# A change to a kernel

A Trainium2 kernel in raw Bass. Each change is traced through the code before it is run; then its result is given, and at the end why.

## The inputs

The reference program's inputs, by name, type and shape:

~~~text
x: float32 [3125, 32]
src: int32 [53125]
dst: int32 [53125]
edge_type_86: int32 [53125]
edge_weight: float32 [53125]
L0_gnn_weight: float32 [16, 32, 32]
L0_gnn_w_comp: float32 [86, 16]
L0_gnn_self_loop_weight: float32 [32, 32]
L0_gnn_A1_w: float32 [32, 32]
L0_gnn_A1_b: float32 [32]
L0_gnn_A2_w: float32 [32, 32]
L0_gnn_A2_b: float32 [32]
L0_gnn_rel_emb: float32 [86, 32]
~~~

## The kernel

This version passes the check below. Parts that the changes do not touch are left out, as marked.

~~~python
from contextlib import ExitStack
import numpy as np
import concourse.bass as bass
import concourse.mybir as mybir
from concourse.alu_op_type import AluOpType as ALU
F32 = mybir.dt.float32
BF16 = mybir.dt.bfloat16
I32 = mybir.dt.int32
U32 = mybir.dt.uint32
ACT = mybir.ActivationFunctionType
AX = mybir.AxisListType.X
P = 128
D = 32
NB = 16
EPS = 1e-5
SLOTS = 25
HALF = 13
HS = 2 * HALF
GC = 4
KT = NB * D // P
BPT = P // D
KEY = 4096
RECIP, SHIFT = 5243, 17
VW = HALF * D
MW = VW + HALF
LW = D + 1
SRCW = P + D
TABW = 3 * D
def graph_kernel(nc, x, src, dst, etype, weight, bases, w_comp, self_w, a1_w, a1_b, a2_w, a2_b, rel_emb, out):
    N, E, R = x.shape[0], src.shape[0], w_comp.shape[0]
    ROWS = N // SLOTS
    PAD = N
    assert N == ROWS * SLOTS and ROWS < P and MW == HALF * LW
    CH = -(-E // (P * GC)) * GC
    GROUPS = CH // GC
    NBLK = 4
    BR = CH // NBLK
    FULL = E // P
    TAIL = E - FULL * P
    LASTROWS = FULL - (NBLK - 1) * BR
    assert CH == BR * NBLK and LASTROWS == BR - 1 and GROUPS % 2 == 0
    NT = -(-SLOTS // 4)
    SQ = 5
    QS = SLOTS // SQ
    src_tab = nc.dram_tensor("src_tab", [P * SLOTS, SRCW], F32).ap()
    dst_tab = nc.dram_tensor("dst_tab", [P * SLOTS, D], F32).ap()
    self_tab = nc.dram_tensor("self_tab", [P * SLOTS, D], F32).ap()
    x1_tab = nc.dram_tensor("x1_tab", [P * SLOTS, LW], F32).ap()
    chunk_tab = nc.dram_tensor("chunk_tab", [CH, 2 * P], F32).ap()
    type_tab = nc.dram_tensor("type_tab", [CH, P], BF16).ap()
    ctx = ExitStack()
    with ctx:
        def sb(name, shape, dt=F32):
            return ctx.enter_context(nc.sbuf_tensor(name, shape, dt))
        def sem(name):
            return ctx.enter_context(nc.semaphore(name))
        def need(eng, s, n):
            if not (isinstance(n, int) and n <= 0):
                eng.wait_ge(s, n)
        ident_i = sb("ident_i", [P, P], I32)
        ident = sb("ident", [P, P])
# ... lines 62 to 91 left out
        comp_p = sb("comp_p", [R, 3, NB], BF16)
        base_w = sb("base_w", [P, KT, D])
        a_raw = sb("a_raw", [P, 2, D])
        prod_w = sb("prod_w", [P, 4, TABW])
# ... lines 96 to 100 left out
        types_b = [sb(f"types_b{i}", [R, GC * P], BF16) for i in range(2)]
        type_hot = [sb(f"type_hot{i}", [R, GC * P], BF16) for i in range(2)]
        gx = [sb(f"gx{i}", [P, GC, SRCW]) for i in range(2)]
        gy = [sb(f"gy{i}", [P, GC, D]) for i in range(2)]
        compT = [sb(f"compT{i}", [3 * NB, GC * P], BF16) for i in range(2)]
        xsT = [sb(f"xsT{i}", [P, GC * P]) for i in range(2)]
        z_rows = sb("z_rows", [P, SLOTS * 2 * P])
        z = [z_rows[:, i * KT * GC * P:(i + 1) * KT * GC * P].rearrange("p (k e) -> p k e", k=KT) for i in range(2)]
        rows = z_rows[:, :].rearrange("p (s e) -> p s e", s=SLOTS)
        yr = [sb(f"yr{i}", [P, GC, D]) for i in range(2)]
        prod = [sb(f"prod{i}", [P, GC, D]) for i in range(2)]
        score = [sb(f"score{i}", [P, GC]) for i in range(2)]
        score_r = [sb(f"score_r{i}", [P, GC]) for i in range(2)]
        att = [sb(f"att{i}", [P, GC]) for i in range(2)]
        att_lo = [sb(f"att_lo{i}", [P, GC, HALF]) for i in range(2)]
        row_hot = [sb(f"row_hot{i}", [P, GC, 2 * P]) for i in range(2)]
        spread = [sb(f"spread{i}", [P, GC, MW]) for i in range(2)]
        counts = sb("counts", [P, CH * HS])
        src_rows = counts[:, 0:SLOTS * SRCW].rearrange("p (s c) -> p s c", c=SRCW)
        before = sb("before", [P, 2, CH])
        last_f = sb("last_f", [P, SLOTS])
# ... lines 122 to 135 left out
        x1 = sb("x1", [P, SLOTS, LW])
        y_out = sb("y_out", [P, SLOTS, D])
        dst_stage = [sb(f"dst_stage{i}", [P, GC], U32) for i in range(2)]
        g1 = [sb(f"g1{i}", [P, GC, LW]) for i in range(2)]
        slot_hot = [sb(f"slot_hot{i}", [P, GC, HALF]) for i in range(2)]
        acc = ctx.enter_context(nc.psum_tensor("acc", [P, 2, 512], F32))
        rep_ps = ctx.enter_context(nc.psum_tensor("rep_ps", [P, 2, 512], F32))
        comp_ps = ctx.enter_context(nc.psum_tensor("comp_ps", [P, 512], F32))
        xs_ps = ctx.enter_context(nc.psum_tensor("xs_ps", [P, 512], F32))
        msg_ps = ctx.enter_context(nc.psum_tensor("msg_ps", [P, 2, GC, D], F32))
        rel_ps = ctx.enter_context(nc.psum_tensor("rel_ps", [P, 2, GC, D], F32))
        pool_const = sem("pool_const")
        dve_const = sem("dve_const")
        pads_set = sem("pads_set")
        idx_loaded = sem("idx_loaded")
        wgt_loaded = sem("wgt_loaded")
        x_loaded = sem("x_loaded")
        par_loaded = sem("par_loaded")
        small_loaded = sem("small_loaded")
        base_loaded = sem("base_loaded")
# ... lines 156 to 172 left out
        turns = sem("turns")
        gathered = [sem(f"gathered{i}") for i in range(2)]
        comp_ready = sem("comp_ready")
        comp_copied = sem("comp_copied")
        xs_ready = sem("xs_ready")
        xs_copied = sem("xs_copied")
        rel_ready = sem("rel_ready")
        rep_ready = sem("rep_ready")
        z_ready = sem("z_ready")
        msg_ready = sem("msg_ready")
        yr_ready = sem("yr_ready")
        prod_ready = sem("prod_ready")
        score_ready = sem("score_ready")
        relu_ready = sem("relu_ready")
        att_ready = sem("att_ready")
        lo_ready = sem("lo_ready")
        att_lo_ready = sem("att_lo_ready")
        hot_ready = sem("hot_ready")
        spread_ready = sem("spread_ready")
        scattered = sem("scattered")
        counted = sem("counted")
        last_ready = sem("last_ready")
# ... lines 195 to 203 left out
        staged1 = sem("staged1")
        gathered1 = [sem(f"gathered1{i}") for i in range(2)]
        slot_ready1 = sem("slot_ready1")
        hot_ready1 = sem("hot_ready1")
        spread_ready1 = sem("spread_ready1")
        scattered1 = sem("scattered1")
        out_ready = sem("out_ready")
        out_stored = sem("out_stored")
        block = ctx.enter_context(nc.Block())
        def group_loop(first, last, step):
            def run(eng):
                t = first
                end = first + (last - first) // 2 * 2
                with eng.Fori(0, (end - first) // 2) as i:
                    for b in range(2):
                        step(2 * i + (first + b), (first + b) % 2)
                for t in range(end, last):
                    step(t, t % 2)
            return run
        @block.sync
        def _(sp):
            nblk = "(b r) e -> r b e"
            def load_edges(tile, ap, s):
                full = ap[0:(NBLK - 1) * BR * P].rearrange("(b r e) -> r b e", r=BR, e=P)
                sp.dma_start(tile[:, 0:NBLK - 1, :], full).then_inc(s, 16)
                rest = ap[(NBLK - 1) * BR * P:FULL * P].rearrange("(r e) -> r e", e=P)
                sp.dma_start(tile[0:LASTROWS, NBLK - 1, :], rest).then_inc(s, 16)
                sp.dma_start(tile[LASTROWS:BR, NBLK - 1, 0:TAIL],
                             ap[FULL * P:E].rearrange("(r e) -> r e", r=1)).then_inc(s, 16)
            sp.wait_ge(pads_set, 6)
            sp.dma_start(x_sb[0:ROWS, :, :], x.rearrange("(r s) f -> r s f", s=SLOTS)).then_inc(x_loaded, 16)
            load_edges(src_n, src, idx_loaded)
            load_edges(dst_n, dst, idx_loaded)
            load_edges(typ_n, etype, idx_loaded)
            load_edges(wgt_n, weight, wgt_loaded)
            for q in range(4):
                rs = slice(q * D, (q + 1) * D)
                sp.dma_start(a_raw[rs, 0, :], a1_w).then_inc(par_loaded, 16)
                sp.dma_start(a_raw[rs, 1, :], a2_w).then_inc(par_loaded, 16)
                sp.dma_start(prod_w[rs, q, 2 * D:3 * D], self_w).then_inc(par_loaded, 16)
            sp.dma_start(bias_t[:, 0, :], a1_b.rearrange("(r f) -> r f", r=1).to_broadcast([P, D])).then_inc(par_loaded, 16)
            sp.dma_start(bias_t[:, 1, :], a2_b.rearrange("(r f) -> r f", r=1).to_broadcast([P, D])).then_inc(par_loaded, 16)
            sp.dma_start(small_raw[:, 0:D], rel_emb).then_inc(small_loaded, 16)
            sp.dma_start(small_raw[:, D:D + NB], w_comp).then_inc(small_loaded, 16)
            sp.dma_start(base_w[:, :, :], bases.rearrange("b i o -> (b i) o").rearrange("(k m) o -> m k o", k=KT)
                         ).then_inc(base_loaded, 16)
            sp.wait_ge(typ_ready, 1)
            sp.dma_start(type_tab.rearrange(nblk, b=NBLK), typ_nb[:, :, :]).then_inc(types_stored, 16)
            sp.wait_ge(tab_ready, BPT + 3 * NT)
            for tab, tile, s in ((src_tab, src_rows, src_stored), (dst_tab, dst_rows, dst_stored),
                                 (self_tab, self_rows, self_stored)):
                sp.dma_start(tab.rearrange("(r s) f -> r (s f)", s=SLOTS),
                             tile[:, :, :].rearrange("p s f -> p (s f)")).then_inc(s, 16)
            sp.wait_ge(nat_ready, 2)
            sp.dma_start(chunk_tab.rearrange(nblk, b=NBLK), chunk_n[:, :, :]).then_inc(chunk_stored, 16)
            sp.wait_ge(types_stored, 16)
            def load_types(t, b):
                need(sp, type_hot_ready, t - 1)
                sp.dma_start(types_b[b][:, :],
                             type_tab[bass.ds(t * GC, GC), :].rearrange("(a c) e -> a (c e)", a=1).to_broadcast([R, GC * P])
                             ).then_inc(types_loaded[b], 16)
            load_types(0, 0)
            load_types(1, 1)
            group_loop(2, GROUPS, load_types)(sp)
            sp.wait_ge(x1_ready, 1)
            sp.dma_start(x1_tab.rearrange("(r s) f -> r (s f)", s=SLOTS),
                         x1[:, :, :].rearrange("p s f -> p (s f)")).then_inc(x1_stored, 16)
            sp.wait_ge(out_ready, 1)
            sp.dma_start(out.rearrange("(r s) f -> r (s f)", s=SLOTS),
                         y_out[0:ROWS, :, :].rearrange("p s f -> p (s f)")).then_inc(out_stored, 16)
            for s in (types_stored, chunk_stored, src_stored, dst_stored, self_stored, x1_stored, out_stored):
                sp.wait_ge(s, 16)
        @block.gpsimd
        def _(pool):
            g = nc.gpsimd
            small = dict(allow_small_or_imprecise_dtypes=True)
            g.iota(ident_i[:, :], [[1, P]], base=0, channel_multiplier=-1).then_inc(pool_const, 1)
            g.iota(rep_i[:, :, :], [[1, NB], [0, D]], base=0, channel_multiplier=-1).then_inc(pool_const, 1)
            g.iota(iota_k[:, :], [[1, 2 * P]], base=0, channel_multiplier=0, **small).then_inc(pool_const, 1)
            g.iota(iota_lo[:, :], [[1, HALF]], base=0, channel_multiplier=0, **small).then_inc(pool_const, 1)
            g.iota(type_id[:, :], [[0, 1]], base=0, channel_multiplier=1, **small).then_inc(pool_const, 1)
            g.iota(node_id[:, :], [[1, SLOTS]], base=0, channel_multiplier=SLOTS, **small).then_inc(pool_const, 1)
            g.iota(pos_key[:, :], [[KEY, P]], base=0, channel_multiplier=0, **small).then_inc(pool_const, 1)
            pool.wait_ge(src_stored, 16)
            pool.wait_ge(dst_stored, 16)
            pool.wait_ge(idx_ready, 1)
            def gather_group(t, b, done):
                need(pool, gathered[b], done)
                g.tensor_copy(stage[b][:, :, :], idx_all[:, :, bass.ds(t * GC, GC)]).then_inc(staged, 1)
                need(pool, score_ready, t - 1)
                need(pool, xs_ready, t - 1)
                pool.wait_ge(staged, t + 1)
                pool.sem_inc(turns, 1)
                for j in range(GC):
                    g.indirect_dma_start(gx[b][:, j, :], None, src_tab,
                                         bass.IndirectOffsetOnAxis(stage[b][:, 0, j:j + 1], 0)).then_inc(gathered[b], 16)
                    g.indirect_dma_start(gy[b][:, j, :], None, dst_tab,
                                         bass.IndirectOffsetOnAxis(stage[b][:, 1, j:j + 1], 0)).then_inc(gathered[b], 16)
            gather_group(0, 0, 0)
            gather_group(1, 1, 0)
            with pool.Fori(1, GROUPS // 2) as i:
                for b in range(2):
                    gather_group(2 * i + b, b, i * (32 * GC))
            pool.wait_ge(chunk_stored, 16)
            pool.wait_ge(self_stored, 16)
            pool.wait_ge(last_ready, 1)
            for s in range(SLOTS):
                g.indirect_dma_start(rows[:, s, :], None, chunk_tab,
                                     bass.IndirectOffsetOnAxis(last_chunk[:, s:s + 1], 0)).then_inc(rows_in[s // SQ], 16)
            for s in range(SLOTS):
                if s % SQ == 0:
                    pool.wait_ge(last_src_ready, s // SQ + 1)
                g.indirect_dma_start(curr[:, s, :], None, self_tab,
                                     bass.IndirectOffsetOnAxis(last_src[:, s:s + 1], 0)).then_inc(curr_in, 16)
            pool.wait_ge(x1_stored, 16)
            def gather_group1(t, b, done):
                need(pool, gathered1[b], done)
                g.tensor_copy(dst_stage[b][:, :], idx_all[:, 1, bass.ds(t * GC, GC)]).then_inc(staged1, 1)
                need(pool, spread_ready1, (t - 1) * GC)
                pool.wait_ge(staged1, t + 1)
                pool.sem_inc(turns, 1)
                for j in range(GC):
                    g.indirect_dma_start(g1[b][:, j, :], None, x1_tab,
                                         bass.IndirectOffsetOnAxis(dst_stage[b][:, j:j + 1], 0)).then_inc(gathered1[b], 16)
            gather_group1(0, 0, 0)
            gather_group1(1, 1, 0)
            with pool.Fori(1, GROUPS // 2) as i:
                for b in range(2):
                    gather_group1(2 * i + b, b, i * (16 * GC))
        @block.tensor
        def _(pe):
            te = nc.tensor
            pe.wait_ge(dve_const, 1)
            pe.wait_ge(nat_ready, 2)
            pe.wait_ge(wgt_loaded, 48)
            for ps, tile in ((acc[:, 0, :], src_nf[:, :, :]), (acc[:, 1, :], chunk_n[:, :, 0:P]),
                             (comp_ps[:, :], wgt_n[:, :, :])):
                for b in range(NBLK):
                    m = te.transpose(ps[:, b * BR:(b + 1) * BR], tile[:, b, :], ident[0:BR, 0:BR])
                m.then_inc(prep_pe, 1)
            pe.wait_ge(x_loaded, 16)
            pe.wait_ge(weights_ready, 1)
            for j in range(NT):
                ns = min(4, SLOTS - 4 * j)
                if j >= 2:
                    pe.wait_ge(xT_copied, j - 1)
                te.transpose(xs_ps[0:ns * D, (j % 2) * P:(j % 2) * P + P],
                             x_sb[:, 4 * j:4 * j + ns, :].rearrange("p s f -> p (s f)"), ident[:, :]
                             ).then_inc(prep_pe, 1)
                pe.wait_ge(xT_copied, j + 1)
                if j >= 2:
                    pe.wait_ge(tab_ready, BPT + 3 * (j - 1))
                te.matmul(rep_ps[:, j % 2, 0:ns * TABW], xT[0:ns * D, j, :],
                          prod_w[0:ns * D, 0:ns, :].rearrange("p s c -> p (s c)"),
                          start=True, stop=True).then_inc(prep_pe, 1)
            pe.wait_ge(idx_ready, 1)
            for h in range(2):
                m = te.matmul(acc[:, h, 0:MW], zeros[:, :], zrow[:, 0:MW], start=True, stop=True)
            m.then_inc(acc_cleared, 1)
            pe.wait_ge(tab_ready, BPT + 3 * NT)
            pe.wait_ge(parts_ready, 1)
            pe.wait_ge(base_loaded, 16)
            def lookups(t, b, got):
                pe.wait_ge(type_hot_ready, t + 1)
                need(pe, comp_copied, t)
                te.matmul(comp_ps[0:3 * NB, :], comp_p[:, :, :].rearrange("r a c -> r (a c)"), type_hot[b][:, :],
                          start=True, stop=True).then_inc(comp_ready, 1)
                need(pe, xs_copied, t)
                pe.wait_ge(gathered[b], got)
                for j in range(GC):
                    m = te.transpose(xs_ps[:, j * P:(j + 1) * P], gx[b][:, j, 0:P], ident[:, :])
                m.then_inc(xs_ready, 1)
                need(pe, yr_ready, t - 1)
                for j in range(GC):
                    for a in range(3):
                        m = te.matmul(rel_ps[:, b, j, :], type_hot[b][:, j * P:(j + 1) * P], rel_p[:, a, :],
                                      start=(a == 0), stop=(a == 2))
                m.then_inc(rel_ready, 1)
            def repeat_comp(t, b, k):
                if k == 0:
                    pe.wait_ge(comp_copied, t + 1)
                need(pe, z_ready, t * KT + k - 1)
                te.matmul(rep_ps[:, k % 2, :], rep[:, k * P:(k + 1) * P], compT[b][:, :],
                          start=True, stop=True).then_inc(rep_ready, 1)
            def scatter(t, b, j):
                if j == 0:
                    pe.wait_ge(hot_ready, t + 1)
                pe.wait_ge(spread_ready, t * GC + j + 1)
                need(pe, counted, t * GC + j)
                for h in range(2):
                    m = te.matmul(acc[:, h, 0:MW], row_hot[b][:, j, h * P:(h + 1) * P], spread[b][:, j, :],
                                  start=False, stop=True, skip_group_check=True)
                m.then_inc(scattered, 1)
            def messages(t, b):
                pe.wait_ge(z_ready, (t + 1) * KT)
                for j in range(GC):
                    for k in range(KT):
                        m = te.matmul(msg_ps[:, b, j, :], z[b][:, k, j * P:(j + 1) * P], base_w[:, k, :],
                                      start=(k == 0), stop=(k == KT - 1))
                m.then_inc(msg_ready, 1)
            lookups(0, 0, 32 * GC)
            for k in range(KT):
                repeat_comp(0, 0, k)
            messages(0, 0)
            lookups(1, 1, 32 * GC)
            def slot(t, b, got):
                repeat_comp(t, b, 0)
                repeat_comp(t, b, 1)
                scatter(t - 1, 1 - b, 0)
                repeat_comp(t, b, 2)
                scatter(t - 1, 1 - b, 1)
                repeat_comp(t, b, 3)
                scatter(t - 1, 1 - b, 2)
                scatter(t - 1, 1 - b, 3)
                messages(t, b)
                if got is not None:
                    lookups(t + 1, 1 - b, got)
            with pe.Fori(0, GROUPS // 2 - 1) as i:
                slot(2 * i + 1, 1, (i + 2) * (32 * GC))
                slot(2 * i + 2, 0, (i + 2) * (32 * GC))
            slot(GROUPS - 1, 1, None)
            for j in range(GC):
                scatter(GROUPS - 1, 1, j)
            pe.wait_ge(acc_read, 1)
            pe.wait_ge(counted, CH)
            for h in range(2):
                m = te.matmul(acc[:, h, 0:MW], zeros[:, :], zrow[:, 0:MW], start=True, stop=True)
            m.then_inc(acc_cleared, 1)
            def scatter1(t, b):
                pe.wait_ge(hot_ready1, t + 1)
                for j in range(GC):
                    pe.wait_ge(spread_ready1, t * GC + (j + 1))
                    for h in range(2):
                        m = te.matmul(acc[:, h, 0:MW], row_hot[b][:, j, h * P:(h + 1) * P], spread[b][:, j, :],
                                      start=False, stop=True, skip_group_check=True)
                    m.then_inc(scattered1, 1)
            with pe.Fori(0, GROUPS // 2) as i:
                for b in range(2):
                    scatter1(2 * i + b, b)
        @block.scalar
        def _(act):
            sc = nc.scalar
            def copy_lookups(t, b):
                act.wait_ge(comp_ready, t + 1)
                need(act, rep_ready, (t - 1) * KT)
                sc.activation(compT[b][:, :], comp_ps[0:3 * NB, :], ACT.Copy).then_inc(comp_copied, 1)
                act.wait_ge(xs_ready, t + 1)
                need(act, z_ready, (t - 1) * KT)
                sc.activation(xsT[b][:, :], xs_ps[:, :], ACT.Copy).then_inc(xs_copied, 1)
            def count(t, j):
                c = t * GC + j
                act.wait_ge(scattered, c + 1)
                sc.activation(counts[:, bass.ds(c * HS, HS)].rearrange("p (h l) -> p h l", h=2),
                              acc[:, :, VW:MW], ACT.Copy).then_inc(counted, 1)
            def attention(t, b):
                act.wait_ge(score_ready, t + 1)
                sc.activation(score_r[b][:, :], score[b][:, :], ACT.Relu, scale=float(D) ** -0.5).then_inc(relu_ready, 1)
                act.wait_ge(relu_ready, t + 1)
                sc.activation(att[b][:, :], score_r[b][:, :], ACT.Tanh).then_inc(att_ready, 1)
            copy_lookups(0, 0)
            attention(0, 0)
            copy_lookups(1, 1)
            def slot(t, b, more):
                count(t - 1, 0)
                attention(t, b)
                count(t - 1, 1)
                count(t - 1, 2)
                count(t - 1, 3)
                if more:
                    copy_lookups(t + 1, 1 - b)
            with act.Fori(0, GROUPS // 2 - 1) as i:
                slot(2 * i + 1, 1, True)
                slot(2 * i + 2, 0, True)
            slot(GROUPS - 1, 1, False)
            for j in range(GC):
                count(GROUPS - 1, j)
            for n in range(2):
                act.wait_ge(var_ready, n + 1)
                sc.activation(std[:, :], var[:, :], ACT.Sqrt, bias=eps_t[:, 0:1], scale=1.0 / D).then_inc(std_ready, 1)
        @block.vector
        def _(ve):
            v = nc.vector
            done = [0]
            def link(ins):
                done[0] += 1
                ins.then_inc(dve, 1)
                ve.wait_ge(dve, done[0])
            def slots_b(ap, n=D):
                return ap.unsqueeze(2).to_broadcast([P, ap.shape[1], n])
            v.memset(src_n[:, NBLK - 1, :], PAD).then_inc(pads_set, 1)
            v.memset(dst_n[:, NBLK - 1, :], PAD).then_inc(pads_set, 1)
# ... lines 495 to 502 left out
            ve.wait_ge(pool_const, 7)
            v.tensor_scalar(ident[:, :], ident_i[:, :], 0.0, None, ALU.is_equal).then_inc(dve_const, 1)
            link(v.tensor_scalar(rep_i[:, :, :], rep_i[:, :, :], NB - 1, None, ALU.bitwise_and))
            link(v.tensor_scalar(rep[:, :], rep_i[:, :, :].rearrange("p b f -> p (b f)"), 0.0, None, ALU.is_equal))
# ... lines 507 to 510 left out
            v.tensor_tensor(chunk_n[:, :, P:2 * P], src_nf[:, :, :],
                            pos_key[0:BR, :].unsqueeze(1).to_broadcast([BR, NBLK, P]), ALU.add).then_inc(nat_ready, 1)
            ve.wait_ge(par_loaded, 14 * 16)
            for q in range(4):
# ... lines 515 to 521 left out
            for j in range(NT):
# ... lines 523 to 528 left out
                bias = [bias_t[:, a, :].unsqueeze(1).to_broadcast([P, ns, D]) for a in range(2)]
                v.tensor_tensor(src_rows[:, s, P:SRCW], got[:, :, 0:D], bias[0], ALU.add).then_inc(tab_ready, 1)
                v.tensor_tensor(dst_rows[:, s, :], got[:, :, D:2 * D], bias[1], ALU.add).then_inc(tab_ready, 1)
                v.tensor_copy(self_rows[:, s, :], got[:, :, 2 * D:3 * D]).then_inc(tab_ready, 1)
            ve.wait_ge(prep_pe, 3)
            for a in range(2):
# ... lines 535 to 542 left out
            link(v.scalar_tensor_tensor(k_all[:, :, :], half_f[:, :, :], float(P), row_f[:, :, :], ALU.mult, ALU.add))
            link(v.scalar_tensor_tensor(lo_all[:, :, :], half_f[:, :, :], -float(HALF), slot_f[:, :, :],
                                        ALU.mult, ALU.add))
            v.memset(has_in[:, :], 0.0).then_inc(idx_ready, 1)
            ve.wait_ge(small_loaded, 32)
# ... lines 548 to 554 left out
            v.memset(last_f[:, :], 0.0).then_inc(parts_ready, 1)
            def type_one_hot(t, b, got):
                ve.wait_ge(types_loaded[b], got)
                need(ve, rel_ready, t - 1)
                v.tensor_scalar(type_hot[b][:, :], types_b[b][:, :], type_id[0:R, 0:1], None,
                                ALU.is_equal).then_inc(type_hot_ready, 1)
            def times_x(t, b, k):
                ve.wait_ge(rep_ready, t * KT + (k + 1))
                if k == 0:
                    ve.wait_ge(xs_copied, t + 1)
                    need(ve, msg_ready, t - 1)
                v.tensor_tensor(z[b][:, k, :], rep_ps[:, k % 2, :], xsT[b][:, :], ALU.mult).then_inc(z_ready, 1)
            def one_hots(t, b, a, hot, lo, hot_sem, lo_sem):
                c = bass.ds(t * GC, GC)
                v.tensor_tensor(lo, iota_lo[:, :].unsqueeze(1).to_broadcast([P, GC, HALF]),
                                lo_all[:, a, c].unsqueeze(2).to_broadcast([P, GC, HALF]),
                                ALU.is_equal).then_inc(lo_sem, 1)
                v.tensor_tensor(hot, iota_k[:, :].unsqueeze(1).to_broadcast([P, GC, 2 * P]),
                                k_all[:, a, c].unsqueeze(2).to_broadcast([P, GC, 2 * P]),
                                ALU.is_equal).then_inc(hot_sem, 1)
            def spread_msg(t, b, j):
                if j == 0:
                    ve.wait_ge(msg_ready, t + 1)
                    ve.wait_ge(att_lo_ready, t + 1)
                v.tensor_tensor(spread[b][:, j, 0:VW].rearrange("p (l f) -> p l f", f=D),
                                att_lo[b][:, j, :].unsqueeze(2).to_broadcast([P, HALF, D]),
                                msg_ps[:, b, j, :].unsqueeze(1).to_broadcast([P, HALF, D]),
                                ALU.mult).then_inc(spread_ready, 1)
            def slot(t, b, got, first=False):
                if not first:
                    spread_msg(t - 1, 1 - b, 0)
                times_x(t, b, 0)
                ve.wait_ge(rel_ready, t + 1)
                v.tensor_tensor(yr[b][:, :, :], rel_ps[:, b, :, :], gy[b][:, :, :], ALU.add).then_inc(yr_ready, 1)
                if not first:
                    spread_msg(t - 1, 1 - b, 1)
                ve.wait_ge(yr_ready, t + 1)
                v.tensor_tensor(prod[b][:, :, :], yr[b][:, :, :], gx[b][:, :, P:SRCW], ALU.mult).then_inc(prod_ready, 1)
                times_x(t, b, 1)
                ve.wait_ge(prod_ready, t + 1)
                need(ve, att_ready, t - 1)
                v.tensor_reduce(score[b][:, :], prod[b][:, :, :], AX, ALU.add).then_inc(score_ready, 1)
                if not first:
                    spread_msg(t - 1, 1 - b, 2)
                times_x(t, b, 2)
                need(ve, scattered, (t - 1) * GC)
                one_hots(t, b, 1, row_hot[b][:, :, :], spread[b][:, :, VW:MW], hot_ready, lo_ready)
                if not first:
                    spread_msg(t - 1, 1 - b, 3)
                times_x(t, b, 3)
                if got is not None:
                    type_one_hot(t + 1, 1 - b, got)
                ve.wait_ge(att_ready, t + 1)
                ve.wait_ge(lo_ready, t + 1)
                v.tensor_tensor(att_lo[b][:, :, :], spread[b][:, :, VW:MW],
                                att[b][:, :].unsqueeze(2).to_broadcast([P, GC, HALF]), ALU.mult).then_inc(att_lo_ready, 1)
            type_one_hot(0, 0, 16)
            ve.wait_ge(gathered[0], 32 * GC)
            slot(0, 0, 16, first=True)
            with ve.Fori(0, GROUPS // 2 - 1) as i:
                ve.wait_ge(gathered[1], (i + 1) * (32 * GC))
                slot(2 * i + 1, 1, i * 16 + 32)
                ve.wait_ge(gathered[0], (i + 2) * (32 * GC))
                slot(2 * i + 2, 0, i * 16 + 32)
            ve.wait_ge(gathered[1], (GROUPS // 2) * (32 * GC))
            slot(GROUPS - 1, 1, None)
            for j in range(GC):
                spread_msg(GROUPS - 1, 1, j)
            ve.wait_ge(counted, CH)
            cnt = counts[:, :].rearrange("p (c s) -> p s c", s=HS)
            for s in range(SLOTS):
                link(v.tensor_scalar(before[:, s % 2, :], cnt[:, s, :], counts[:, (CH - 1) * HS + s:(CH - 1) * HS + s + 1],
                                     0.0, ALU.is_lt, ALU.add, accum_out=last_f[:, s:s + 1]))
            v.tensor_copy(last_chunk[:, :], last_f[:, :]).then_inc(last_ready, 1)
            ve.wait_ge(scattered, CH)
            v.tensor_scalar(has_in[:, :], counts[:, (CH - 1) * HS:(CH - 1) * HS + SLOTS], 0.0, None, ALU.is_gt)
            v.tensor_copy(h0[:, 0:HALF, :], acc[:, 0, 0:VW].rearrange("p (l f) -> p l f", f=D))
            link(v.tensor_copy(h0[:, HALF:SLOTS, :],
                               acc[:, 1, 0:(SLOTS - HALF) * D].rearrange("p (l f) -> p l f", f=D)))
            v.memset(score[0][:, :], 0.0).then_inc(acc_read, 1)
            for q in range(QS):
                ss = slice(q * SQ, (q + 1) * SQ)
                ve.wait_ge(rows_in[q], 16 * SQ)
                for s in range(q * SQ, (q + 1) * SQ):
                    m = v.scalar_tensor_tensor(keyed[:, s, :], rows[:, s, 0:P], node_id[:, s:s + 1], rows[:, s, P:2 * P],
                                               ALU.is_equal, ALU.mult)
                link(m)
                link(v.tensor_reduce(key_f[:, ss], keyed[:, ss, :], AX, ALU.max))
                link(v.tensor_copy(key_u[:, ss], key_f[:, ss]))
                v.tensor_scalar(last_src[:, ss], key_u[:, ss], KEY - 1, None, ALU.bitwise_and).then_inc(last_src_ready, 1)
            def layer_norm(h, o, n):
                link(v.tensor_reduce(mean[:, :], h[:, :, :], AX, ALU.add))
                link(v.tensor_scalar(mean[:, :], mean[:, :], 1.0 / D, None, ALU.mult))
                link(v.tensor_tensor(cen[:, :, :], h[:, :, :], slots_b(mean[:, :]), ALU.subtract))
                link(v.tensor_tensor(sq[:, :, :], cen[:, :, :], cen[:, :, :], ALU.mult))
                v.tensor_reduce(var[:, :], sq[:, :, :], AX, ALU.add).then_inc(var_ready, 1)
                ve.wait_ge(std_ready, n)
                link(v.reciprocal(rstd[:, :], std[:, :]))
                link(v.tensor_tensor(o, cen[:, :, :], slots_b(rstd[:, :]), ALU.mult))
# ... lines 654 to 657 left out
            layer_norm(h1, x1[:, :, 0:D], 1)
            v.memset(score[0][:, :], 0.0).then_inc(x1_ready, 1)
            def spread1(t, b, got, reuse):
                if reuse:
                    ve.wait_ge(scattered1, (t - 1) * GC)
# ... lines 663 to 665 left out
                v.tensor_tensor(att_lo[b][:, :, :], slot_hot[b][:, :, :],
                                w_all[:, c].unsqueeze(2).to_broadcast([P, GC, HALF]), ALU.mult).then_inc(att_lo_ready, 1)
                ve.wait_ge(att_lo_ready, t + (GROUPS + 1))
                ve.wait_ge(gathered1[b], got)
                for j in range(GC):
                    v.tensor_tensor(spread[b][:, j, :].rearrange("p (l f) -> p l f", f=LW),
                                    att_lo[b][:, j, :].unsqueeze(2).to_broadcast([P, HALF, LW]),
                                    g1[b][:, j, :].unsqueeze(1).to_broadcast([P, HALF, LW]),
                                    ALU.mult).then_inc(spread_ready1, 1)
            spread1(0, 0, 16 * GC, False)
            spread1(1, 1, 16 * GC, False)
# ... lines 677 to 686 left out
            layer_norm(h0, y_out[:, :, :], 2)
            v.memset(score[0][:, :], 0.0).then_inc(out_ready, 1)
_INS = ["x", "src", "dst", "edge_type_86", "edge_weight", "L0_gnn_weight", "L0_gnn_w_comp", "L0_gnn_self_loop_weight",
        "L0_gnn_A1_w", "L0_gnn_A1_b", "L0_gnn_A2_w", "L0_gnn_A2_b", "L0_gnn_rel_emb"]
def kernel(**inputs):
# ... lines 692 to 697 left out
    for name in _INS:
        a = _np.ascontiguousarray(inputs[name])
        arrays[f"in_{name}_dram"] = a
        args.append(nc.dram_tensor(f"in_{name}_dram", a.shape, _mybir.dt.from_np(a.dtype), kind="ExternalInput").ap())
    shape = tuple(inputs["x"].shape)
    out = nc.dram_tensor("out_0_dram", shape, _mybir.dt.float32, kind="ExternalOutput").ap()
# ... lines 704 to 707 left out
~~~

## The check

Each version is built for the chip and then run in the instruction-level simulator with its race detector on. The run must end, and the outputs must be finite and agree with the reference within bounds. A version can fail by a data race, a semaphore race, a deadlock, NaN or inf, wrong values, a read of memory that it has not written, or a refusal by the build. The simulator fills memory that was never written with NaN and refuses most reads of bytes that still belong to an earlier tile. The race detector takes semaphore waits and drains, with what follows from them, as order. Queue order serves between TensorE's matmuls and transposes, except in the row-tile case below; on another engine it does not order a compute instruction's write after an earlier compute instruction's read, whatever the distance. It also counts as data races, when nothing orders them, two engines on one PSUM bank and 32-partition quadrant, reads included; two matmuls from different row tiles of one tiling mode into one bank and quadrant; and two Pool instructions in which different Q7 cores both read or both write the same 16 partitions, the cores being counted from each operand's start partition. A wait on an engine's compute instruction covers its earlier compute instructions. Most reads of SBUF or PSUM bytes last written under another tensor's name are refused, padding included.

## Change 1, to the kernel above

~~~diff
--- before.py
+++ after.py
@@ -107,6 +107,7 @@
         z_rows = sb("z_rows", [P, SLOTS * 2 * P])
         z = [z_rows[:, i * KT * GC * P:(i + 1) * KT * GC * P].rearrange("p (k e) -> p k e", k=KT) for i in range(2)]
         rows = z_rows[:, :].rearrange("p (s e) -> p s e", s=SLOTS)
+        msgT = [sb(f"msgT{i}", [P, P]) for i in range(2)]
         yr = [sb(f"yr{i}", [P, GC, D]) for i in range(2)]
         prod = [sb(f"prod{i}", [P, GC, D]) for i in range(2)]
         score = [sb(f"score{i}", [P, GC]) for i in range(2)]
@@ -142,8 +143,9 @@
         rep_ps = ctx.enter_context(nc.psum_tensor("rep_ps", [P, 2, 512], F32))
         comp_ps = ctx.enter_context(nc.psum_tensor("comp_ps", [P, 512], F32))
         xs_ps = ctx.enter_context(nc.psum_tensor("xs_ps", [P, 512], F32))
-        msg_ps = ctx.enter_context(nc.psum_tensor("msg_ps", [P, 2, GC, D], F32))
-        rel_ps = ctx.enter_context(nc.psum_tensor("rel_ps", [P, 2, GC, D], F32))
+        msgT_ps = ctx.enter_context(nc.psum_tensor("msgT_ps", [P, P], F32))
+        rel_msg_ps = ctx.enter_context(nc.psum_tensor("rel_msg_ps", [P, 4, GC, D], F32))
+        rel_ps, msg_ps = rel_msg_ps[:, 0:2, :, :], rel_msg_ps[:, 2:4, :, :]
         pool_const = sem("pool_const")
         dve_const = sem("dve_const")
         pads_set = sem("pads_set")
@@ -179,6 +181,8 @@
         rel_ready = sem("rel_ready")
         rep_ready = sem("rep_ready")
         z_ready = sem("z_ready")
+        msgT_ready = sem("msgT_ready")
+        msgT_copied = sem("msgT_copied")
         msg_ready = sem("msg_ready")
         yr_ready = sem("yr_ready")
         prod_ready = sem("prod_ready")
@@ -210,16 +214,20 @@
         out_ready = sem("out_ready")
         out_stored = sem("out_stored")
         block = ctx.enter_context(nc.Block())
-        def group_loop(first, last, step):
-            def run(eng):
-                t = first
-                end = first + (last - first) // 2 * 2
-                with eng.Fori(0, (end - first) // 2) as i:
-                    for b in range(2):
-                        step(2 * i + (first + b), (first + b) % 2)
-                for t in range(end, last):
-                    step(t, t % 2)
-            return run
+        def pairs(eng, first, last, step):
+            with eng.Fori(first // 2, last // 2) as i:
+                for b in range(2):
+                    step(2 * i + b, b)
+        def slots(eng, slot):
+            slot(0, 0, 0, mid=False, old=False)
+            slot(1, 1, 0, old=False)
+            with eng.Fori(1, GROUPS // 2 - 1) as i:
+                for b in range(2):
+                    slot(2 * i + b, b, i)
+            slot(GROUPS - 2, 0, GROUPS // 2 - 1)
+            slot(GROUPS - 1, 1, GROUPS // 2 - 1, ahead=False)
+            slot(GROUPS, 0, GROUPS // 2, new=False, ahead=False)
+            slot(GROUPS + 1, 1, GROUPS // 2, new=False, mid=False, ahead=False)
         @block.sync
         def _(sp):
             nblk = "(b r) e -> r b e"
@@ -264,7 +272,7 @@
                              ).then_inc(types_loaded[b], 16)
             load_types(0, 0)
             load_types(1, 1)
-            group_loop(2, GROUPS, load_types)(sp)
+            pairs(sp, 2, GROUPS, load_types)
             sp.wait_ge(x1_ready, 1)
             sp.dma_start(x1_tab.rearrange("(r s) f -> r (s f)", s=SLOTS),
                          x1[:, :, :].rearrange("p s f -> p (s f)")).then_inc(x1_stored, 16)
@@ -373,7 +381,7 @@
                 for j in range(GC):
                     m = te.transpose(xs_ps[:, j * P:(j + 1) * P], gx[b][:, j, 0:P], ident[:, :])
                 m.then_inc(xs_ready, 1)
-                need(pe, yr_ready, t - 1)
+                need(pe, yr_ready, t)
                 for j in range(GC):
                     for a in range(3):
                         m = te.matmul(rel_ps[:, b, j, :], type_hot[b][:, j * P:(j + 1) * P], rel_p[:, a, :],
@@ -394,36 +402,33 @@
                     m = te.matmul(acc[:, h, 0:MW], row_hot[b][:, j, h * P:(h + 1) * P], spread[b][:, j, :],
                                   start=False, stop=True, skip_group_check=True)
                 m.then_inc(scattered, 1)
-            def messages(t, b):
-                pe.wait_ge(z_ready, (t + 1) * KT)
+            def messages(t, b, k):
+                if k == 0:
+                    pe.wait_ge(z_ready, (t + 1) * KT)
+                    need(pe, msgT_copied, t)
                 for j in range(GC):
-                    for k in range(KT):
-                        m = te.matmul(msg_ps[:, b, j, :], z[b][:, k, j * P:(j + 1) * P], base_w[:, k, :],
-                                      start=(k == 0), stop=(k == KT - 1))
-                m.then_inc(msg_ready, 1)
+                    m = te.matmul(msgT_ps[j * D:(j + 1) * D, :], base_w[:, k, :], z[b][:, k, j * P:(j + 1) * P],
+                                  start=(k == 0), stop=(k == KT - 1))
+                if k == KT - 1:
+                    m.then_inc(msgT_ready, 1)
+            def turn_messages(t, b):
+                pe.wait_ge(msgT_copied, t + 1)
+                te.transpose(msg_ps[:, b, :, :].rearrange("p c f -> p (c f)"), msgT[b][:, :], ident[:, :]
+                             ).then_inc(msg_ready, 1)
+            def slot(t, b, half, new=True, mid=True, old=True, ahead=True):
+                for j in range(GC):
+                    if new:
+                        repeat_comp(t, b, j)
+                    if mid:
+                        messages(t - 1, 1 - b, j)
+                    if old:
+                        scatter(t - 2, b, j)
+                if ahead:
+                    lookups(t + 1, 1 - b, (half + 1 if b == 0 else half + 2) * (32 * GC))
+                if mid:
+                    turn_messages(t - 1, 1 - b)
             lookups(0, 0, 32 * GC)
-            for k in range(KT):
-                repeat_comp(0, 0, k)
-            messages(0, 0)
-            lookups(1, 1, 32 * GC)
-            def slot(t, b, got):
-                repeat_comp(t, b, 0)
-                repeat_comp(t, b, 1)
-                scatter(t - 1, 1 - b, 0)
-                repeat_comp(t, b, 2)
-                scatter(t - 1, 1 - b, 1)
-                repeat_comp(t, b, 3)
-                scatter(t - 1, 1 - b, 2)
-                scatter(t - 1, 1 - b, 3)
-                messages(t, b)
-                if got is not None:
-                    lookups(t + 1, 1 - b, got)
-            with pe.Fori(0, GROUPS // 2 - 1) as i:
-                slot(2 * i + 1, 1, (i + 2) * (32 * GC))
-                slot(2 * i + 2, 0, (i + 2) * (32 * GC))
-            slot(GROUPS - 1, 1, None)
-            for j in range(GC):
-                scatter(GROUPS - 1, 1, j)
+            slots(pe, slot)
             pe.wait_ge(acc_read, 1)
             pe.wait_ge(counted, CH)
             for h in range(2):
@@ -459,24 +464,26 @@
                 act.wait_ge(score_ready, t + 1)
                 sc.activation(score_r[b][:, :], score[b][:, :], ACT.Relu, scale=float(D) ** -0.5).then_inc(relu_ready, 1)
                 act.wait_ge(relu_ready, t + 1)
+                need(act, att_lo_ready, t - 1)
                 sc.activation(att[b][:, :], score_r[b][:, :], ACT.Tanh).then_inc(att_ready, 1)
+            def slot(t, b, half, new=True, mid=True, old=True, ahead=True):
+                if old:
+                    count(t - 2, 0)
+                if new:
+                    attention(t, b)
+                if old:
+                    count(t - 2, 1)
+                    count(t - 2, 2)
+                if mid:
+                    act.wait_ge(msgT_ready, t)
+                    need(act, msg_ready, t - 2)
+                    sc.activation(msgT[1 - b][:, :], msgT_ps[:, :], ACT.Copy).then_inc(msgT_copied, 1)
+                if old:
+                    count(t - 2, 3)
+                if ahead:
+                    copy_lookups(t + 1, 1 - b)
             copy_lookups(0, 0)
-            attention(0, 0)
-            copy_lookups(1, 1)
-            def slot(t, b, more):
-                count(t - 1, 0)
-                attention(t, b)
-                count(t - 1, 1)
-                count(t - 1, 2)
-                count(t - 1, 3)
-                if more:
-                    copy_lookups(t + 1, 1 - b)
-            with act.Fori(0, GROUPS // 2 - 1) as i:
-                slot(2 * i + 1, 1, True)
-                slot(2 * i + 2, 0, True)
-            slot(GROUPS - 1, 1, False)
-            for j in range(GC):
-                count(GROUPS - 1, j)
+            slots(act, slot)
             for n in range(2):
                 act.wait_ge(var_ready, n + 1)
                 sc.activation(std[:, :], var[:, :], ACT.Sqrt, bias=eps_t[:, 0:1], scale=1.0 / D).then_inc(std_ready, 1)
@@ -562,7 +569,7 @@
                 ve.wait_ge(rep_ready, t * KT + (k + 1))
                 if k == 0:
                     ve.wait_ge(xs_copied, t + 1)
-                    need(ve, msg_ready, t - 1)
+                    need(ve, msgT_ready, t - 1)
                 v.tensor_tensor(z[b][:, k, :], rep_ps[:, k % 2, :], xsT[b][:, :], ALU.mult).then_inc(z_ready, 1)
             def one_hots(t, b, a, hot, lo, hot_sem, lo_sem):
                 c = bass.ds(t * GC, GC)
@@ -580,46 +587,45 @@
                                 att_lo[b][:, j, :].unsqueeze(2).to_broadcast([P, HALF, D]),
                                 msg_ps[:, b, j, :].unsqueeze(1).to_broadcast([P, HALF, D]),
                                 ALU.mult).then_inc(spread_ready, 1)
-            def slot(t, b, got, first=False):
-                if not first:
-                    spread_msg(t - 1, 1 - b, 0)
-                times_x(t, b, 0)
-                ve.wait_ge(rel_ready, t + 1)
-                v.tensor_tensor(yr[b][:, :, :], rel_ps[:, b, :, :], gy[b][:, :, :], ALU.add).then_inc(yr_ready, 1)
-                if not first:
-                    spread_msg(t - 1, 1 - b, 1)
-                ve.wait_ge(yr_ready, t + 1)
-                v.tensor_tensor(prod[b][:, :, :], yr[b][:, :, :], gx[b][:, :, P:SRCW], ALU.mult).then_inc(prod_ready, 1)
-                times_x(t, b, 1)
-                ve.wait_ge(prod_ready, t + 1)
-                need(ve, att_ready, t - 1)
-                v.tensor_reduce(score[b][:, :], prod[b][:, :, :], AX, ALU.add).then_inc(score_ready, 1)
-                if not first:
-                    spread_msg(t - 1, 1 - b, 2)
-                times_x(t, b, 2)
-                need(ve, scattered, (t - 1) * GC)
-                one_hots(t, b, 1, row_hot[b][:, :, :], spread[b][:, :, VW:MW], hot_ready, lo_ready)
-                if not first:
-                    spread_msg(t - 1, 1 - b, 3)
-                times_x(t, b, 3)
-                if got is not None:
-                    type_one_hot(t + 1, 1 - b, got)
-                ve.wait_ge(att_ready, t + 1)
-                ve.wait_ge(lo_ready, t + 1)
-                v.tensor_tensor(att_lo[b][:, :, :], spread[b][:, :, VW:MW],
-                                att[b][:, :].unsqueeze(2).to_broadcast([P, GC, HALF]), ALU.mult).then_inc(att_lo_ready, 1)
+            def slot(t, b, half, new=True, mid=True, old=True, ahead=True):
+                if old:
+                    spread_msg(t - 2, b, 0)
+                if new:
+                    times_x(t, b, 0)
+                    ve.wait_ge(rel_ready, t + 1)
+                    ve.wait_ge(gathered[b], (half + 1) * (32 * GC))
+                    v.tensor_tensor(yr[b][:, :, :], rel_ps[:, b, :, :], gy[b][:, :, :], ALU.add).then_inc(yr_ready, 1)
+                if old:
+                    spread_msg(t - 2, b, 1)
+                if new:
+                    times_x(t, b, 1)
+                    ve.wait_ge(yr_ready, t + 1)
+                    v.tensor_tensor(prod[b][:, :, :], yr[b][:, :, :], gx[b][:, :, P:SRCW], ALU.mult
+                                    ).then_inc(prod_ready, 1)
+                if old:
+                    spread_msg(t - 2, b, 2)
+                if new:
+                    times_x(t, b, 2)
+                    ve.wait_ge(prod_ready, t + 1)
+                    need(ve, relu_ready, t - 1)
+                    v.tensor_reduce(score[b][:, :], prod[b][:, :, :], AX, ALU.add).then_inc(score_ready, 1)
+                if old:
+                    spread_msg(t - 2, b, 3)
+                if new:
+                    times_x(t, b, 3)
+                if ahead:
+                    type_one_hot(t + 1, 1 - b, (half + 1 if b == 1 else half) * 16 + 16)
+                if mid:
+                    u, c = t - 1, 1 - b
+                    need(ve, scattered, (u - 1) * GC)
+                    one_hots(u, c, 1, row_hot[c][:, :, :], spread[c][:, :, VW:MW], hot_ready, lo_ready)
+                    ve.wait_ge(att_ready, u + 1)
+                    ve.wait_ge(lo_ready, u + 1)
+                    v.tensor_tensor(att_lo[c][:, :, :], spread[c][:, :, VW:MW],
+                                    att[c][:, :].unsqueeze(2).to_broadcast([P, GC, HALF]), ALU.mult
+                                    ).then_inc(att_lo_ready, 1)
             type_one_hot(0, 0, 16)
-            ve.wait_ge(gathered[0], 32 * GC)
-            slot(0, 0, 16, first=True)
-            with ve.Fori(0, GROUPS // 2 - 1) as i:
-                ve.wait_ge(gathered[1], (i + 1) * (32 * GC))
-                slot(2 * i + 1, 1, i * 16 + 32)
-                ve.wait_ge(gathered[0], (i + 2) * (32 * GC))
-                slot(2 * i + 2, 0, i * 16 + 32)
-            ve.wait_ge(gathered[1], (GROUPS // 2) * (32 * GC))
-            slot(GROUPS - 1, 1, None)
-            for j in range(GC):
-                spread_msg(GROUPS - 1, 1, j)
+            slots(ve, slot)
             ve.wait_ge(counted, CH)
             cnt = counts[:, :].rearrange("p (c s) -> p s c", s=HS)
             for s in range(SLOTS):
~~~

### Trace

1. Hunks in order.
 - `msgT`: two new SBUF tiles, 512 B per partition each.
 - PSUM: `msgT_ps` (512 B) is new; `rel_ps` and `msg_ps` become slices of one 2048 B tensor, `rel_msg_ps`.
 - Semaphores `msgT_ready` and `msgT_copied` are new.
 - `group_loop` becomes `pairs` and `slots` (three-stage pipeline, slots 0 to GROUPS+1).
 - PE: `lookups` waits `yr_ready` at t; `messages` makes a transposed product by k; `turn_messages` transposes it; `scatter` lags two groups.
 - ACT: copies `msgT_ps`, and `attention` waits `att_lo_ready`.
 - DVE: `times_x` waits `msgT_ready`; one-hots and `att_lo` lag one group, spreads two; the `gathered` wait moves inside `slot`.

2. PSUM space. `acc` 2 banks, `rep_ps` 2, `comp_ps` 1, `xs_ps` 1, then `msgT_ps` and `rel_msg_ps`. Could 512 B followed by 2048 B straddle a bank? In the passing code, PE's rel writes for group t follow messages(t-1) with nothing holding them against DVE's `spread_msg(t-1,...)`. Had the old 1024 B tensors shared a bank, that would have been a conflict. So small tensors get separate banks, and the total is 8. SBUF grows by 1 KiB, which is small.

3. Operands of the product. `base_w[:, k, :]` is [128,32], z's slice [128,128], output [32,128] at partition j*32: 0, 32, 64, 96. The Trainium skill's tensor-engine page allows these column tiles. All use K=128, so one row tile. Four accumulation groups are open at once in one bank: does a start destroy another's sum? The PSUM page says a first matmul clears bank × written quadrants, and each j owns one quadrant. k=0 has start, k=3 has stop; other matmuls in between go to other banks. Closed.
 Layout: partition j*32+f, column e; the transpose gives row e, column j*32+f, which is `msg_ps[e,b,j,f]`. Correct and fp32 throughout.

4. Shared rel/msg bank: can PE write while DVE reads? Middle slot t: `lookups(t+1)` waits `yr_ready` ≥ t+1, so yr(t) has read. It follows `scatter(t-2,b,3)`, which waits `spread_ready` ≥ (t-2)*4+4, so every spread of t-2 has read. `turn_messages(t-1)` is after both on PE.
 DVE's next reads are in slot t+1: `spread_msg(t-1,...,0)` waits `msg_ready` ≥ t, which covers that transpose and the earlier rel(t+1). yr(t+1) comes after it on DVE. PE next writes the bank in `lookups(t+2)`, behind yr(t+1) and scatter(t-1,3).
 Starts: slot 0 has only lookups(0), then yr(0), then lookups(1) after `yr_ready` 1. Slot 1 has lookups(2) after `yr_ready` 2, then turn(0).

5. The same at the end, where `ahead=False`. Slot GROUPS-1 has no lookup, so is yr(GROUPS-1) ordered before turn(GROUPS-2)? `repeat_comp(t,b,3)` waits `z_ready` ≥ 4t+2, so times_x(t,1) is done, and that comes after yr(t) on DVE. A wait on an engine's compute instruction covers its earlier compute instructions. Closed. Slot GROUPS has only spreads, closed by scatter(GROUPS-2,3).

6. `msgT_ps` and `msgT`. PE's k=0 waits `msgT_copied` ≥ t before overwriting. ACT waits `msgT_ready` ≥ t for group t-1, and `msg_ready` ≥ t-2, so the transpose of t-3, the previous reader of that buffer, is finished. PE's transpose waits `msgT_copied`. The full 128×128 is written before reading.

7. z, rep and type buffers. z[b] of t waits `msgT_ready` ≥ t-1: products of t-2 are done. `types_loaded` for t+1: slot 0 needs 16, slot 1 32, slot 2i 16i+16, slot 2i+1 16i+32; each matches the load count. `type_hot` reuse waits `rel_ready` ≥ t for writing t+1. The `pairs` loop runs i=1..GROUPS/2-1, groups 2 onward, and GROUPS is even.

8. Gathers. PE for t+1: b=0 gives (half+1)*128, b=1 gives (half+2)*128; buffer counts agree. DVE waits (half+1)*128 before yr. Can later increments meet these waits? Pool's refill of t+2 waits `score_ready` and `xs_ready` at t+1, both raised after those waits. Ordered.

9. Same-engine write-after-read. prod[b](t) against score(t-2): DVE's `att_lo` of t-2 waited `att_ready` ≥ t-1, which follows relu(t-2), which waited score(t-2). yr[b](t) against prod(t-2): DVE waited `prod_ready`. score(t) waits `relu_ready` ≥ t-1. att(t) waits `att_lo_ready` ≥ t-1. score_r(t) on ACT against tanh(t-2): `score_ready` t+1 comes after DVE's `att_ready` t-1 wait. Closed.

10. Spread and hot buffers. In slot t, u=t-1: `scattered` ≥ (t-2)*4 finishes scatter(t-3), the last reader of `row_hot[c]` and `spread[c]`. That scatter had waited for spread_msg(t-3), so overwriting `att_lo[c]` and the VW:MW columns is ordered. spread_msg(t-2) writing 0:VW lies behind the wait made for u=t-2.

11. Deadlock, middle slot. PE: rep0, m0, scat0, rep1, m1, scat1, rep2, m2, scat2, which needs count(t-2,1); ACT places that after `attention(t)`, which needs score(t), after times_x(t,2). That needs rep2, already issued. rep3 then m3 precede scat3; scat3 needs count(t-2,2), before ACT's msgT copy, and that copy needs m3 and the transpose of t-3, issued in an earlier slot. `lookups(t+1)` needs type_one_hot(t+1), which DVE issues before its `att_ready` wait. `turn_messages` needs the copy. No cycle.
 Slot 1: ACT runs attention(1), then copies group 0 after `msgT_ready` 1. Slots GROUPS and GROUPS+1 only drain.

12. Totals after the loop. `counts` needs 4000 floats for `src_rows`, so CH is over 150 and the slots helper's short cases do not arise. `att_lo_ready` gets GROUPS increments (slots 1..GROUPS), matching `t + (GROUPS + 1)`. `counted` and `scattered` reach CH. `rows` overlays z only after `last_ready`, behind `counted` CH. Part of `spread1` and its loop is left out; the printed part agrees.

13. Weighing: no fault followed. The riskiest new access is the transpose into the bank shared with rel, closed by `need(pe, yr_ready, t)` and scatter's `spread_ready` wait, with the last slot closed by `z_ready`. The forecast is a pass; the remaining doubt is allocation or a builder rule not printed.

Verdict before the run: it passes the check (chance of passing: 88 in 100).

### Result

The version passed the check.

## Why change 1 passed

A near version failed with a data race:

~~~text
PsumBankConflict: PSUM bank conflict (core 0): DVE READ(msg_bank) and the earlier PE WRITE(msg_bank) both use PSUM bank 6, partitions 0-31, and nothing orders them: the earlier instruction is PE instruction #106 and engine DVE is only synchronized with PE instructions through #104.
Prior Instruction I-720 :  PE Matmult wait:S[msgT_copied]>=R[PE_tmp_717] out=[dt.float32@msg_bank_set:[[384, 32], [1, 128]]] in=[dt.float32@z_rows_set+2048:[[6400, 128], [1, 128]], dt.float32@base_w_set:[[128, 128], [1, 32]]] start_tensor_calc=True stop_tensor_calc=False tile_size=(128, 32) tile_position=(0, 0) 
[cut]
~~~

From that version to this one:

~~~diff
--- before.py
+++ after.py
@@ -144,8 +144,7 @@
         comp_ps = ctx.enter_context(nc.psum_tensor("comp_ps", [P, 512], F32))
         xs_ps = ctx.enter_context(nc.psum_tensor("xs_ps", [P, 512], F32))
-        msg_bank = ctx.enter_context(nc.psum_tensor("msg_bank", [P, 3, GC, D], F32))
-        msgT_ps = msg_bank[:, 0, :, :].rearrange("p c f -> p (c f)")
-        msg_ps = msg_bank[:, 1:3, :, :]
-        rel_ps = ctx.enter_context(nc.psum_tensor("rel_ps", [P, 2, GC, D], F32))
+        msgT_ps = ctx.enter_context(nc.psum_tensor("msgT_ps", [P, P], F32))
+        rel_msg_ps = ctx.enter_context(nc.psum_tensor("rel_msg_ps", [P, 4, GC, D], F32))
+        rel_ps, msg_ps = rel_msg_ps[:, 0:2, :, :], rel_msg_ps[:, 2:4, :, :]
         pool_const = sem("pool_const")
         dve_const = sem("dve_const")
@@ -383,5 +382,5 @@
                     m = te.transpose(xs_ps[:, j * P:(j + 1) * P], gx[b][:, j, 0:P], ident[:, :])
                 m.then_inc(xs_ready, 1)
-                need(pe, yr_ready, t - 1)
+                need(pe, yr_ready, t)
                 for j in range(GC):
                     for a in range(3):
~~~

The delicate place is the bank that `rel_msg_ps` gives to both `rel_ps` and `msg_ps`: PE writes it and DVE reads it. In slot t both PE writers come late. `lookups(t+1)` and `turn_messages(t-1)` follow `scatter(t-2, b, 3)`, whose `spread_ready` wait shows that all four `spread_msg` reads of t-2 are done. `yr` of t is done too: `need(pe, yr_ready, t)` says so, and `repeat_comp(t, b, 3)` already implies it, waiting for `times_x(t, b, 1)`, which DVE issues later. DVE's next reads follow its `msg_ready` wait.

The early PE writer is `messages(t-1, 1-b, k)`, interleaved with the scatters while DVE still runs `spread_msg(t-2, ...)`. Its output `msgT_ps` now has its own bank, read by ACT alone under `msgT_ready` and `msgT_copied`. The near version placed `msgT_ps` and `msg_ps` together in `msg_bank`. Its message names the opening matmul (I-720, `start_tensor_calc=True`, waiting on `msgT_copied`) and a DVE read in bank 6; the read is likely `spread_msg`, as the DVE instruction is not printed. Disjoint columns do not help: the rule, in the checker and the Trainium skill's PSUM page, is bank and 32-partition quadrant. A chip run is not run.

The trace in hindsight. The forecast was right. Step 4 decided it, ordering both late PE writers against the DVE reads of the shared bank; step 5 carried this to the slots without a lookup, and step 6 covered `msgT_ps`, whose only reader is ACT. The pass settles step 2's placement and step 13's allocation doubt for the simulator; the message's bank 6 fits step 2's count of two, two, one and one banks before it. Step 12 left part of `spread1` open, and the verdict did not rest on it.

To carry over. When PSUM tensors are regrouped into one bank, check each engine's writes against the other engine's reads of the whole bank and quadrant, above all a writer interleaved early in a pipelined slot, before the wait that covers those reads.
